# A change to a kernel

A Trainium2 kernel in Tile for eight cores. Each change is traced through the code before it is run; then its result is given, and at the end why.

## The inputs

From the reference program:

~~~python
kernel_name = 'mk_xattn_ffn_d1_seqx_r4_c67632'
~~~

The reference program's inputs, by name, type and shape, before any split over the cores:

~~~text
x: bfloat16 [8, 256, 512]
ctx_2048: bfloat16 [8, 256, 512]
L0_xattn_ssm_kernel: bfloat16 [32, 512]
L0_xattn_D: bfloat16 [32]
L0_ffn_w1: bfloat16 [2048, 512]
L0_ffn_b1: bfloat16 [2048]
L0_ffn_w2: bfloat16 [512, 2048]
L0_ffn_b2: bfloat16 [512]
~~~

## The kernel

This version passes the check below.

~~~python
from contextlib import ExitStack
from types import SimpleNamespace
import concourse.bass as bass
import concourse.tile as tile
from concourse import libnrt, masks, mybir
DT = mybir.dt
ALU = mybir.AluOpType
ACT = mybir.ActivationFunctionType
AX = mybir.AxisListType
N_CORES = 8
ALL = ("core_a", "core_b", "hbm")
def input_shard_spec():
    return {
        "x": (None, ALL, None),
        "ctx_2048": (None, ALL, None),
        "L0_xattn_ssm_kernel": (ALL, None),
        "L0_xattn_D": (ALL,),
        "L0_ffn_w1": (ALL, None),
        "L0_ffn_w2": (None, ALL),
    }
def kernel(tc: tile.TileContext, ins: dict, outs: list) -> None:
    nc = tc.nc
    x, ctx = ins["x"], ins["ctx_2048"]
    ker, dvec = ins["L0_xattn_ssm_kernel"], ins["L0_xattn_D"]
    w1, b1, w2, b2 = ins["L0_ffn_w1"], ins["L0_ffn_b1"], ins["L0_ffn_w2"], ins["L0_ffn_b2"]
    out = outs[0]
    bf, fp, hf = DT.bfloat16, DT.float32, DT.float16
    P, L, HID = 128, 512, 2048
    MAGIC = 1536.0
    TINY = 1e-28
    with (
        tc.sbuf_pool(name="const", bufs=1) as cp,
        tc.sbuf_pool(name="work", bufs=2) as wp,
        tc.tile_pool(name="dram", bufs=1, space=bass.MemoryType.DRAM) as dp,
        tc.psum_pool(name="ps_t", bufs=2) as ps_t,
        tc.psum_pool(name="ps_mm", bufs=2) as ps_mm,
        tc.psum_pool(name="ps_x", bufs=2) as ps_x,
        ExitStack() as head,
        ExitStack() as coll,
    ):
        head.enter_context(tc.manual_schedule())
        C = SimpleNamespace()
        A, B = 1, 0
        w1T = cp.tile([P, 8, 4, 256], bf, name="w1T")
        w2T = cp.tile([P, 8, 2, 512], bf, name="w2T")
        wst = cp.tile([P, 8, 2], fp, name="wst")
        gat = cp.tile([P, 2, 8, L], bf, name="gat")
        ctxn = cp.tile([P, 2, L], bf, name="ctxn")
        xn = cp.tile([P, 2, L], bf, name="xn")
        zk = cp.tile([1, 128], bf, name="zk")
        kpd = dp.tile([1, 256], bf, name="kpd")
        T = [cp.tile([P, 2, L], bf, name=f"T{t}") for t in range(2)]
        dB = cp.tile([P, 4], bf, name="dB")
        w1n = cp.tile([P, 2, L], bf, name="w1n")
        w2n = cp.tile([P, 4, 256], bf, name="w2n")
        b1r = cp.tile([P, HID], bf, name="b1r")
        b2r = cp.tile([P, L], bf, name="b2r")
        idb = cp.tile([P, P], bf, name="idb")
        idh = cp.tile([P, P], hf, name="idh")
        anti = cp.tile([P, P], bf, name="anti")
        ones = cp.tile([P, P], fp, name="ones")
        half = cp.tile([P, 1], fp, name="half")
        warm = cp.tile([P, 1], fp, name="warm")
        zz = cp.tile([P, L], bf, name="zz")
        iv2 = [cp.tile([P, P], bf, name=f"iv2{t}") for t in range(2)]
        kap = ker[:, :]
        def rows(src, t):
            return src[:, 16 * t : 16 * t + 16, :].rearrange("b c l -> c b l")
        nc.vector.memset(idb[:], 0.0)
        nc.vector.memset(half[:], -0.5)
        nc.vector.memset(zz[:], 0.0)
        nc.vector.memset(zk[:], 0.0)
        nc.sync.dma_start(out=ctxn[:, A, :], in_=rows(ctx, A))
        nc.scalar.dma_start(
            out=T[A][:], in_=bass.AP(kap.tensor, kap.offset + 2 * L - 127, [[1, P], [L, 2], [1, L]])
        )
        nc.sync.dma_start(out=dB[:], in_=dvec[:].partition_broadcast(P))
        nc.sync.dma_start(out=w1n[:], in_=w1[:, :].rearrange("(i p) d -> p i d", p=P))
        nc.scalar.activation(warm[:], half[:], ACT.Gelu)
        nc.gpsimd.affine_select(
            out=idb[:], in_=idb[:], compare_op=ALU.not_equal, fill=1.0, base=0,
            pattern=[[-1, P]], channel_multiplier=1,
        )
        nc.gpsimd.dma_start(out=xn[:, A, :], in_=rows(x, A))
        nc.gpsimd.dma_start(out=kpd[:, 128:256], in_=ker[0:1, 0:128])
        gf = gat[:].rearrange("p t r l -> p (t r l)").bitcast(fp)
        nc.gpsimd.memset(gf[:, 0:1536], 0.0)
        nc.scalar.copy(gf[:, 1536:3072], half[:].to_broadcast([P, 1536]))
        nc.sync.dma_start(out=w2n[:], in_=w2[:, :].rearrange("(i p) d -> p i d", p=P))
        nc.sync.dma_start(out=kpd[:, 0:128], in_=zk[:])
        nc.sync.dma_start(out=ctxn[:, B, :], in_=rows(ctx, B))
        nc.sync.dma_start(out=xn[:, B, :], in_=rows(x, B))
        nc.sync.dma_start(
            out=T[B][:, 1, :], in_=bass.AP(kap.tensor, kap.offset + L - 127, [[1, P], [1, L]])
        )
        nc.sync.dma_start(
            out=T[B][:, 0, 128:512], in_=bass.AP(kap.tensor, kap.offset + 1, [[1, P], [1, 384]])
        )
        nc.sync.dma_start(
            out=T[B][:, 0, 0:128], in_=bass.AP(kpd[:].tensor, kpd[:].offset + 1, [[1, P], [1, P]])
        )
        nc.vector.tensor_copy(idh[:], idb[:])
        ia = idb[:]
        nc.vector.tensor_copy(anti[:], bass.AP(ia.tensor, ia.offset + P - 1, [list(ia.ap[0]), [-1, P]]))
        nc.vector.memset(ones[:], 1.0)
        for t in range(2):
            nc.vector.memset(iv2[t][:], 0.0)
        nc.vector.memset(gf[:, 3072:4096], 0.0)
        def warmup(n):
            d = ps_x.tile([P, L], fp, name="dummy", tag="x1")
            for _ in range(n):
                nc.tensor.matmul(d[:], zz[:, 0:P], zz[:], start=True, stop=True)
        myw1 = cp.tile([P, 4, 256], bf, name="myw1")
        myw2 = cp.tile([P, 2, 512], bf, name="myw2")
        myst = cp.tile([P, 2], fp, name="myst")
        mys4 = cp.tile([P, 2, 2], fp, name="mys4")
        wmean = cp.tile([P, 2], fp, name="wmean")
        S = [{}, {}]
        x1s = [None, None]
        if True:
            def ctx_rev(t):
                cr = wp.tile([P, L], bf, name="cr")
                cb = ctxn[:, t, :]
                nc.vector.tensor_copy(cr[:], bass.AP(cb.tensor, cb.offset + L - 1, [list(cb.ap[0]), [-1, L]]))
                S[t]["cr"] = cr
            def ctx_tr(t):
                pk = ps_t.tile([P, 4, P], bf, name="pk", tag="pt")
                for m in range(4):
                    nc.tensor.transpose(pk[:, m, :], S[t]["cr"][:, (3 - m) * P : (4 - m) * P], idb[:])
                kx = wp.tile([P, 2, 4, 96], bf, name="kx")
                pkv = pk[:].rearrange("p m (h c) -> p h m c", h=2)
                nc.vector.tensor_copy(kx[:, :, :, 0:64], pkv)
                nc.scalar.copy(kx[:, :, :, 64:96], pkv[:, :, :, 0:32])
                S[t]["kx"] = kx
                S[t]["kv"] = wp.tile([P, 2, 4, 288], bf, name="kv")
            def kv_mul(t, m):
                kx, kv = S[t]["kx"], S[t]["kv"]
                if m == 4:
                    nc.vector.tensor_mul(kv[:, :, :, 256:288], kx[:, :, :, 0:32], kx[:, :, :, 32:64])
                    return
                kb = kx[:, 0, m, 0:64]
                pd = list(kb.ap[0])
                nc.vector.tensor_mul(
                    kv[:, :, m, 0:256].rearrange("p h (e c) -> p h e c", e=4),
                    bass.AP(kb.tensor, kb.offset, [pd, [384, 2], [0, 4], [1, 64]]),
                    bass.AP(kb.tensor, kb.offset, [pd, [384, 2], [8, 4], [1, 64]]),
                )
            def q_stats(t, st=None):
                mv = wp.tile([P, 2], fp, name="mv")
                rs = wp.tile([P, 1], fp, name="rs")
                if st is None:
                    st = wp.tile([P, 6], fp, name="st")
                    nc.vector.bn_stats(st[:], xn[:, t, :])
                nc.vector.bn_aggr(mv[:], st[:])
                nc.vector.tensor_scalar(rs[:], mv[:, 1:2], 1e-5, None, op0=ALU.add)
                nc.gpsimd.tensor_tensor(rs[:], rs[:], half[:], op=ALU.pow)
                S[t].update(mv=mv, rs=rs)
            def q_norm(t):
                qn = wp.tile([P, L], bf, name="qn")
                nc.vector.tensor_scalar(
                    qn[:], xn[:, t, :], S[t]["mv"][:, 0:1], S[t]["rs"][:], op0=ALU.subtract, op1=ALU.mult
                )
                S[t]["qn"] = qn
            def q_tr(t):
                pq = ps_t.tile([P, 4, P], bf, name="pq", tag="pt")
                for m in range(4):
                    nc.tensor.transpose(pq[:, m, :], S[t]["qn"][:, m * P : m * P + P], idb[:])
                S[t]["pq"] = pq
            def q_ext(t):
                qx = wp.tile([P, 4, 2, 128], bf, name="qx")
                pqv = S[t]["pq"][:].rearrange("p m (h c) -> p m h c", h=2)
                nc.vector.tensor_copy(qx[:, :, :, 0:64], pqv)
                nc.scalar.copy(qx[:, :, :, 64:120], pqv[:, :, :, 0:56])
                S[t]["qx"] = qx
            def t_mask(t):
                tv = T[t][:, :, 0:P]
                nc.gpsimd.affine_select(
                    out=tv, in_=tv, compare_op=ALU.is_ge, fill=0.0, base=-127,
                    pattern=[[0, 2], [1, P]], channel_multiplier=1,
                )
            def t_diag(t, eng):
                if eng is nc.vector:
                    for h in range(2):
                        eng.scalar_tensor_tensor(
                            T[t][:, h, 0:P], anti[:], dB[:, 2 * t + h : 2 * t + h + 1], T[t][:, h, 0:P],
                            op0=ALU.mult, op1=ALU.add,
                        )
                    return
                jd = wp.tile([P, 2, P], bf, name="jd")
                eng.tensor_mul(
                    jd[:],
                    anti[:].unsqueeze(1).to_broadcast([P, 2, P]),
                    dB[:, 2 * t : 2 * t + 2].unsqueeze(2).to_broadcast([P, 2, P]),
                )
                tv = T[t][:, :, 0:P]
                eng.tensor_add(tv, tv, jd[:])
            def conv(t, lb):
                kv = S[t]["kv"]
                y = ps_mm.tile([P, 2, 512], fp, name="y", tag="mm")
                for h in range(2):
                    for m in range(lb + 1):
                        d = lb - m
                        nc.tensor.matmul(
                            y[:, h, 0:288], T[t][:, h, P * d : P * d + P], kv[:, h, m, :],
                            start=(m == 0), stop=(m == lb),
                        )
                Y = wp.tile([P, 2, 5, 88], bf, name="Y", bufs=3)
                ye = y[:, :, 0:256].rearrange("p h (e c) -> p h e c", e=4)
                nc.scalar.copy(Y[:, :, 0:4, 24:88], ye)
                nc.scalar.copy(
                    Y[:, :, 4, 24:88].rearrange("p h (r c) -> p h r c", r=2),
                    y[:, :, 256:288].unsqueeze(2).to_broadcast([P, 2, 2, 32]),
                )
                nc.scalar.copy(Y[:, :, 1:4, 0:24], ye[:, :, 1:4, 40:64])
                S[t]["Y", lb] = Y
            def zmul(t, lb):
                Y, qx = S[t]["Y", lb], S[t]["qx"]
                Z = wp.tile([P, 8, 2, 64], bf, name="Z", bufs=3)
                qb, yb = qx[:, lb, 0, :], Y[:, 0, 0, :]
                qp, yp = list(qb.ap[0]), list(yb.ap[0])
                nc.vector.tensor_mul(
                    Z[:, 0:5, :, :],
                    bass.AP(yb.tensor, yb.offset + 24, [yp, [88, 5], [440, 2], [1, 64]]),
                    bass.AP(qb.tensor, qb.offset, [qp, [8, 5], [128, 2], [1, 64]]),
                )
                nc.vector.tensor_mul(
                    Z[:, 5:8, :, :],
                    bass.AP(yb.tensor, yb.offset + 88 + 16, [yp, [80, 3], [440, 2], [1, 64]]),
                    bass.AP(qb.tensor, qb.offset + 56, [qp, [-8, 3], [128, 2], [1, 64]]),
                )
                S[t]["Z", lb] = Z
            def dsum(t, lb):
                x1, Z = x1s[t], S[t]["Z", lb]
                xs = x1[:, lb * P : lb * P + P]
                for d in range(8):
                    nc.tensor.matmul(xs, Z[:, d, :, :], idb[:], start=(d == 0), stop=False)
                nc.tensor.matmul(xs, idb[:], xn[:, t, lb * P : lb * P + P], start=False, stop=True)
            def f_stats(t, part):
                lo, hi = ((0, 384), (384, 512))[part]
                s, x1 = S[t], x1s[t]
                if part == 0:
                    s["st2"] = wp.tile([P, 2, 6], fp, name="st2")
                    s["ext"] = wp.tile([P, 4], fp, name="ext")
                nc.vector.bn_stats(s["st2"][:, part, :], x1[:, lo:hi])
                nc.vector.tensor_reduce(s["ext"][:, 2 * part : 2 * part + 1], x1[:, lo:hi], axis=AX.X, op=ALU.max)
                if part == 1:
                    mv = wp.tile([P, 2], fp, name="mv2")
                    nc.vector.bn_aggr(mv[:], s["st2"][:])
                    kk = wp.tile([P, 1], fp, name="kk")
                    nc.vector.tensor_scalar(
                        kk[:], mv[:, 1:2], 512 * (1 + 1e-6), 512e-11, op0=ALU.mult, op1=ALU.add
                    )
                    nc.gpsimd.tensor_tensor(kk[:], kk[:], half[:], op=ALU.pow)
                    s.update(mv2=mv, kk=kk)
                nc.vector.tensor_reduce(
                    s["ext"][:, 2 * part + 1 : 2 * part + 2], x1[:, lo:hi], axis=AX.X, op=ALU.min
                )
            def f_scale(t):
                s = S[t]
                mv, kk = s["mv2"], s["kk"]
                nm = wp.tile([P, 1], fp, name="nm")
                nc.vector.tensor_scalar(nm[:], mv[:, 0:1], -1.0, None, op0=ALU.mult)
                dm = wp.tile([P, 4], fp, name="dm")
                nc.vector.tensor_scalar(dm[:], s["ext"][:], mv[:, 0:1], kk[:], op0=ALU.subtract, op1=ALU.mult)
                mc = wp.tile([P, 1], fp, name="mc")
                nc.vector.tensor_reduce(mc[:], dm[:], axis=AX.X, op=ALU.max, apply_absolute_value=True)
                nc.vector.tensor_scalar(mc[:], mc[:], 1e-5, 1.0 / 127, op0=ALU.max, op1=ALU.mult)
                rc = wp.tile([P, 1], fp, name="rc")
                nc.vector.reciprocal(rc[:], mc[:])
                sc = wp.tile([P, 1], fp, name="sc")
                nc.vector.tensor_mul(sc[:], rc[:], kk[:])
                bq = wp.tile([P, 1], fp, name="bq")
                nc.vector.tensor_scalar(bq[:], sc[:], nm[:], MAGIC, op0=ALU.mult, op1=ALU.add)
                s.update(mc=mc, sc=sc, bq=bq)
            def f_quant(t, act):
                s = S[t]
                q16 = wp.tile([P, L], hf, name="q16")
                if act:
                    nc.scalar.activation(q16[:], x1s[t][:], ACT.Identity, bias=s["bq"][:], scale=s["sc"][:])
                else:
                    nc.vector.tensor_scalar(q16[:], x1s[t][:], s["sc"][:], s["bq"][:], op0=ALU.mult, op1=ALU.add)
                s["q16"] = q16
            def f_tr(t):
                s = S[t]
                pq = ps_t.tile([P, 4, P], hf, name="pq2", tag="pt")
                for m in range(4):
                    nc.tensor.transpose(pq[:, m, :], s["q16"][:, m * P : m * P + P], idh[:])
                qT = wp.tile([P, 4, P], bf, name="qT")
                nc.vector.tensor_scalar(qT[:], pq[:], -MAGIC, None, op0=ALU.add)
                s["qT"] = qT
            def f_bias(t):
                s = S[t]
                de = wp.tile([P, 1], fp, name="de")
                nc.vector.tensor_mul(de[:], s["mc"][:], wmean[:, 0:1])
                iv = wp.tile([P, 1], fp, name="iv")
                nc.vector.reciprocal(iv[:], de[:])
                nc.vector.tensor_copy(iv2[t][:, 0:1], iv[:])
                nc.vector.tensor_tensor(iv2[t][:, 1:2], iv[:], iv2[t][:, 0:1], op=ALU.subtract)
                s["de"] = de
            def f_bias_tr(t):
                s = S[t]
                pv = ps_t.tile([P, P], bf, name="pv", tag="pt")
                nc.tensor.transpose(pv[:], iv2[t][:], idb[:])
                ivT = wp.tile([P, P], bf, name="ivT")
                nc.vector.tensor_copy(ivT[:], pv[:])
                s["ivT"] = ivT
            def f_res(t):
                xb = wp.tile([P, L], fp, name="xb")
                xc = wp.tile([P, L], fp, name="xc")
                nc.scalar.copy(xc[:], x1s[t][:])
                nc.gpsimd.tensor_add(xb[:], xc[:], b2r[:])
                S[t]["xb"] = xb
            def mm1(t, n, bias=True):
                s = S[t]
                if n == 0:
                    s["g"] = wp.tile([P, HID], bf, name="g")
                    s["ss4"] = wp.tile([P, 4], fp, name="ss4")
                if n % 2 == 0:
                    s["h"] = ps_mm.tile([P, 2, 512], fp, name="h", tag="mm")
                hh = s["h"][:, n % 2, :]
                for k in range(4):
                    nc.tensor.matmul(
                        hh, s["qT"][:, k, :], w1T[:, 2 * n : 2 * n + 2, k, :], start=(k == 0), stop=False
                    )
                if bias:
                    mm1b(t, n)
            def mm1b(t, n):
                s = S[t]
                hh = s["h"][:, n % 2, :]
                nc.tensor.matmul(hh, s["ivT"][:], b1r[:, n * 512 : n * 512 + 512], start=False, stop=True)
                gs = s["g"][:, n * 512 : n * 512 + 512]
                nc.scalar.activation(gs, hh, ACT.Gelu, scale=s["de"][:])
            def f_sq(t, n):
                s = S[t]
                sq = wp.tile([P, 512], bf, name="sq")
                nc.scalar.activation(
                    sq[:], s["g"][:, n * 512 : n * 512 + 512], ACT.Square, accum_out=s["ss4"][:, n : n + 1]
                )
            def f_max(t, n):
                s = S[t]
                gs = s["g"][:, n * 512 : n * 512 + 512]
                ab = wp.tile([P, 512], DT.uint16, name="ab")
                nc.vector.tensor_scalar(ab[:], gs.bitcast(DT.uint16), 0x7FFF, None, op0=ALU.bitwise_and)
                if n == 0:
                    s["fo"] = ab[:].bitcast(bf)
                else:
                    fo = wp.tile([P, 512], bf, name="fo")
                    nc.vector.tensor_tensor(fo[:], s["fo"], ab[:].bitcast(bf), op=ALU.max)
                    s["fo"] = fo[:]
            def f_max_end(t):
                s = S[t]
                f2 = wp.tile([P, 256], bf, name="f2")
                nc.vector.tensor_tensor(f2[:], s["fo"][:, 0:256], s["fo"][:, 256:512], op=ALU.max)
                am2 = wp.tile([P, 1], fp, name="am2")
                nc.vector.tensor_reduce(am2[:], f2[:], axis=AX.X, op=ALU.max)
                r2 = wp.tile([P, 1], fp, name="r2")
                nc.vector.tensor_scalar(
                    r2[:], am2[:], 1e-5 * (HID * 1e-6) ** 0.5, 1.0 / 127, op0=ALU.max, op1=ALU.mult
                )
                nc.vector.reciprocal(r2[:], r2[:])
                s.update(am2=am2, r2=r2)
                s["h16"] = wp.tile([P, HID], hf, name="h16")
            def f_hq(t, c):
                s = S[t]
                sl = slice(c * 1024, c * 1024 + 1024)
                nc.vector.tensor_scalar(
                    s["h16"][:, sl], s["g"][:, sl], s["r2"][:], MAGIC, op0=ALU.mult, op1=ALU.add
                )
            def f_d2(t):
                s = S[t]
                k2 = wp.tile([P, 1], fp, name="k2")
                nc.vector.tensor_reduce(k2[:], s["ss4"][:], axis=AX.X, op=ALU.add)
                nc.vector.tensor_scalar(k2[:], k2[:], HID * 1e-6, None, op0=ALU.add)
                nc.gpsimd.tensor_tensor(k2[:], k2[:], half[:], op=ALU.pow)
                s["k2"] = k2
            def f_d2b(t):
                s = S[t]
                m2 = wp.tile([P, 1], fp, name="m2")
                nc.vector.tensor_scalar(m2[:], s["am2"][:], s["k2"][:], 1e-5, op0=ALU.mult, op1=ALU.max)
                dd = wp.tile([P, 1], fp, name="dd")
                nc.vector.tensor_scalar(dd[:], m2[:], wmean[:, 1:2], 1.0 / 127, op0=ALU.mult, op1=ALU.mult)
                s["dd"] = dd
            def htrans(t, c):
                s = S[t]
                if c == 0:
                    s["hT"] = wp.tile([P, 16, P], bf, name="hT")
                ph = ps_t.tile([P, 4, P], hf, name="ph", tag="pt")
                for i in range(4):
                    m = 4 * c + i
                    nc.tensor.transpose(ph[:, i, :], s["h16"][:, m * P : m * P + P], idh[:])
                hs = s["hT"][:, 4 * c : 4 * c + 4, :]
                if c % 2 == 0:
                    nc.scalar.activation(hs, ph[:], ACT.Copy, bias=-MAGIC)
                else:
                    nc.vector.tensor_scalar(hs, ph[:], -MAGIC, None, op0=ALU.add)
            def mm2(t, lo, hi, ms):
                s = S[t]
                s["o"] = ps_mm.tile([P, 2, 512], fp, name="o", tag="mm")
                o = s["o"][:, 0, 0 : hi - lo]
                for m in ms:
                    nc.tensor.matmul(
                        o, s["hT"][:, m, :], w2T[:, m // 2, m % 2, lo:hi],
                        start=(m == 0), stop=(m == 15),
                    )
            def finish(t, lo, hi, sem):
                s = S[t]
                ob = wp.tile([P, hi - lo], bf, name="ob", bufs=3, tag="ob")
                nc.vector.scalar_tensor_tensor(
                    ob[:], s["o"][:, 0, 0 : hi - lo], s["dd"][:], s["xb"][:, lo:hi], op0=ALU.mult, op1=ALU.add
                )
                for arm in tc.SwitchCoreId([mybir.EngineType.Pool]):
                    me = arm.logical % 8
                    phys = [
                        libnrt.logical_to_physical_core_id(r, arm.node_id_4, trn_type="TRN2")
                        for r in range(arm.logical - me, arm.logical - me + 8)
                    ]
                    em = [libnrt.get_dma_mask_from_physical(ph, phys[0]) for ph in phys]
                    if me:
                        pa = libnrt.PhysicalAddress.from_phys(phys[0])
                        C.cc.remote_dma(
                            gat[:, t, me, lo:hi], ob[:], remote_sem=sem,
                            pid=pa.pnc, routing_id=arm.pa.rid, dma_engine_mask=em[me],
                        )
                    else:
                        n = sum(bin(mk).count("1") for mk in em[1:])
                        C.cc.wait_inc(sem, n, acquire=[gat[:, t, 1:8, lo:hi]])
                nc.scalar.dma_start(out=out[:, 16 * t : 16 * t + 16, lo:hi].rearrange("b c l -> c b l"), in_=ob[:])
                for r in range(1, 8):
                    c0 = 32 * r + 16 * t
                    eng = nc.gpsimd if r % 2 else nc.sync
                    eng.dma_start(out=out[:, c0 : c0 + 16, lo:hi].rearrange("b c l -> c b l"), in_=gat[:, t, r, lo:hi])
            def wtrans1(j):
                pt = ps_t.tile([P, 2, 256], bf, name="pt", tag="pt")
                for d in range(2):
                    for i in range(2):
                        nc.tensor.transpose(
                            pt[:, d, i * P : i * P + P], w1n[:, i, (2 * j + d) * P : (2 * j + d + 1) * P], idb[:]
                        )
                nc.scalar.activation(myw1[:, 2 * j : 2 * j + 2, :], pt[:], ACT.Sign)
            def send1():
                return C.cc.remote_dma_broadcast_einops(
                    w1T[:], myw1[:], remote_sem=C.sems[0], repeat="R p a b -> S p R a b"
                )
            def wabs(i, c):
                sv = (w1n, w2n)[i][:].rearrange("p a b -> p (a b)")
                asc = wp.tile([P, 512], bf, name="asc")
                nc.scalar.activation(
                    asc[:], sv[:, 512 * c : 512 * c + 512], ACT.Abs, accum_out=mys4[:, i, c : c + 1]
                )
            def wstat():
                pm = ps_t.tile([P, 4], fp, name="pm", tag="pt")
                nc.tensor.matmul(pm[:], ones[:], mys4[:].rearrange("p a b -> p (a b)"), start=True, stop=True)
                nc.vector.tensor_reduce(myst[:], pm[:].rearrange("p (a b) -> p a b", a=2), axis=AX.X, op=ALU.add)
                return C.cc.remote_dma_broadcast_einops(
                    wst[:], myst[:], remote_sem=C.sems[2], repeat="R p a -> S p R a"
                )
            def wmeans():
                nc.gpsimd.tensor_add(wst[:, 0:4, :], wst[:, 0:4, :], wst[:, 4:8, :])
                nc.gpsimd.tensor_add(wst[:, 0:2, :], wst[:, 0:2, :], wst[:, 2:4, :])
                nc.gpsimd.tensor_add(wst[:, 0, :], wst[:, 0, :], wst[:, 1, :])
                nc.gpsimd.tensor_scalar(wmean[:], wst[:, 0, :], 1.0 / (HID * L), TINY, op0=ALU.mult, op1=ALU.max)
            def wtrans2(i):
                pt = ps_t.tile([P, 512], bf, name="pt", tag="pt")
                for o in range(4):
                    nc.tensor.transpose(pt[:, o * P : o * P + P], w2n[:, o, i * P : i * P + P], idb[:])
                nc.scalar.activation(myw2[:, i, :], pt[:], ACT.Sign)
            def send2():
                return C.cc.remote_dma_broadcast_einops(
                    w2T[:], myw2[:], remote_sem=C.sems[1], repeat="R p a b -> S p R a b"
                )
            warmup(5)
            ctx_rev(A)
            ctx_tr(A)
            t_mask(A)
            t_diag(A, nc.gpsimd)
            stA = wp.tile([P, 6], fp, name="st")
            nc.vector.bn_stats(stA[:], xn[:, A, :])
            kv_mul(A, 4)
            q_stats(A, stA)
            warmup(4)
            kv_mul(A, 0)
            kv_mul(A, 1)
            C.cc = coll.enter_context(
                tc.collective(
                    replica_groups=[list(range(N_CORES))],
                    shared_outs=[w1T[:], w2T[:], wst[:], gat[:]],
                    sems=6,
                )
            )
            C.sems = C.cc.sems
            nc.gpsimd.memset(b1r[:].bitcast(fp), 0.0)
            conv(A, 0)
            q_norm(A)
            q_tr(A)
            q_ext(A)
            conv(A, 1)
            kv_mul(A, 2)
            zmul(A, 0)
            ctx_rev(B)
            stB = wp.tile([P, 6], fp, name="st")
            nc.vector.bn_stats(stB[:], xn[:, B, :])
            t_mask(B)
            t_diag(B, nc.gpsimd)
            head.close()
            actreg = ExitStack()
            actreg.enter_context(tc.manual_schedule(engines={mybir.EngineType.Activation, mybir.EngineType.Pool}))
            x1s[A] = ps_x.tile([P, L], fp, name="x1", tag="x1")
            x1s[B] = ps_x.tile([P, L], fp, name="x1", tag="x1")
            wtrans1(0)
            kv_mul(A, 3)
            conv(A, 2)
            wtrans1(1)
            i1 = send1()
            zmul(A, 1)
            dsum(A, 0)
            conv(A, 3)
            q_stats(B, stB)
            ctx_tr(B)
            wabs(0, 0)
            zmul(A, 2)
            dsum(A, 1)
            q_norm(B)
            q_tr(B)
            kv_mul(B, 0)
            kv_mul(B, 4)
            conv(B, 0)
            dsum(A, 2)
            zmul(A, 3)
            kv_mul(B, 1)
            q_ext(B)
            wabs(0, 1)
            conv(B, 1)
            dsum(A, 3)
            kv_mul(B, 2)
            zmul(B, 0)
            wabs(1, 0)
            conv(B, 2)
            kv_mul(B, 3)
            dsum(B, 0)
            zmul(B, 1)
            f_stats(A, 0)
            f_stats(A, 1)
            wabs(1, 1)
            conv(B, 3)
            dsum(B, 1)
            zmul(B, 2)
            f_scale(A)
            i3 = wstat()
            f_quant(A, True)
            dsum(B, 2)
            zmul(B, 3)
            f_tr(A)
            f_stats(B, 0)
            dsum(B, 3)
            f_stats(B, 1)
            C.cc.wait_inc(C.sems[2], i3, acquire=[wst[:]])
            wmeans()
            f_scale(B)
            f_bias(A)
            f_bias_tr(A)
            f_quant(B, True)
            wtrans2(0)
            wtrans2(1)
            nc.gpsimd.dma_start(out=b1r[0:2, :], in_=b1[:].partition_broadcast(2))
            nc.gpsimd.dma_start(out=b2r[:], in_=b2[:].partition_broadcast(P))
            i2 = send2()
            C.cc.wait_inc(C.sems[0], i1, acquire=[w1T[:]])
            C.cc.wait_inc(C.sems[1], i2, acquire=[w2T[:]])
            actreg.close()
            mm1(A, 0, False)
            mm1(A, 1, False)
            mm1b(A, 0)
            mm1b(A, 1)
            f_bias(B)
            f_sq(A, 0)
            f_sq(A, 1)
            f_max(A, 0)
            mm1(A, 2)
            f_sq(A, 2)
            f_tr(B)
            f_bias_tr(B)
            f_max(A, 1)
            mm1(A, 3)
            f_sq(A, 3)
            f_max(A, 2)
            f_max(A, 3)
            mm1(B, 0)
            f_sq(B, 0)
            f_max_end(A)
            f_hq(A, 0)
            f_hq(A, 1)
            mm1(B, 1)
            f_sq(B, 1)
            f_d2(A)
            f_max(B, 0)
            htrans(A, 0)
            htrans(A, 1)
            mm1(B, 2)
            f_sq(B, 2)
            f_max(B, 1)
            f_d2b(A)
            htrans(A, 2)
            htrans(A, 3)
            mm1(B, 3)
            f_sq(B, 3)
            f_max(B, 2)
            f_max(B, 3)
            f_max_end(B)
            f_hq(B, 0)
            f_hq(B, 1)
            f_res(A)
            mm2(A, 0, 512, range(16))
            f_d2(B)
            f_res(B)
            htrans(B, 0)
            htrans(B, 1)
            f_d2b(B)
            htrans(B, 2)
            htrans(B, 3)
            finish(A, 0, 512, C.sems[3])
            mm2(B, 0, 256, range(16))
            finish(B, 0, 256, C.sems[4])
            mm2(B, 256, 512, range(16))
            finish(B, 256, 512, C.sems[5])
            coll.close()
~~~

## The check

Each version is built for the chip and then run in the instruction-level simulator with its race detector on. The run must end, and the outputs must be finite and agree with the reference within bounds. A version can fail by a data race, a semaphore race, a deadlock, NaN or inf, wrong values, a read of memory that it has not written, or a refusal by the build. The simulator fills memory that was never written with NaN and refuses most reads of bytes that still belong to an earlier tile. Tile gives a tile its slot at its first write; tiles of one tag take their slots in the order in which the code first writes them, while other ready work may be reordered; a deadlock over slots is found when the kernel is built. The race detector takes semaphore waits and drains, with what follows from them, as order. Queue order serves between TensorE's matmuls and transposes, except in the row-tile case below; on another engine it does not order a compute instruction's write after an earlier compute instruction's read, whatever the distance. It also counts as data races, when nothing orders them, two engines on one PSUM bank and 32-partition quadrant, reads included; two matmuls from different row tiles of one tiling mode into one bank and quadrant; and two Pool instructions in which different Q7 cores both read or both write the same 16 partitions, the cores being counted from each operand's start partition. A wait on an engine's compute instruction covers its earlier compute instructions. Most reads of SBUF or PSUM bytes last written under another tensor's name are refused, padding included.

## Change 1, to the kernel above

~~~diff
--- before.py
+++ after.py
@@ -27,7 +27,8 @@
     bf, fp, hf = DT.bfloat16, DT.float32, DT.float16
     P, L, HID = 128, 512, 2048
     MAGIC = 1536.0
-    TINY = 1e-28
+    FL = 1e-5 / 127
+    TINY = 1e-28 * FL
     with (
         tc.sbuf_pool(name="const", bufs=1) as cp,
         tc.sbuf_pool(name="work", bufs=2) as wp,
@@ -60,6 +61,9 @@
         anti = cp.tile([P, P], bf, name="anti")
         ones = cp.tile([P, P], fp, name="ones")
         half = cp.tile([P, 1], fp, name="half")
+        plush = cp.tile([P, 1], fp, name="plush")
+        mone = cp.tile([P, 1], fp, name="mone")
+        magic = cp.tile([P, 1], fp, name="magic")
         warm = cp.tile([P, 1], fp, name="warm")
         zz = cp.tile([P, L], bf, name="zz")
         iv2 = [cp.tile([P, P], bf, name=f"iv2{t}") for t in range(2)]
@@ -102,7 +106,10 @@
         nc.vector.tensor_copy(idh[:], idb[:])
         ia = idb[:]
         nc.vector.tensor_copy(anti[:], bass.AP(ia.tensor, ia.offset + P - 1, [list(ia.ap[0]), [-1, P]]))
-        nc.vector.memset(ones[:], 1.0)
+        nc.vector.memset(ones[:], FL / (HID * L))
+        nc.vector.memset(plush[:], 0.5)
+        nc.vector.memset(mone[:], -1.0)
+        nc.vector.memset(magic[:], MAGIC)
         for t in range(2):
             nc.vector.memset(iv2[t][:], 0.0)
         nc.vector.memset(gf[:, 3072:4096], 0.0)
@@ -114,14 +121,14 @@
         myw2 = cp.tile([P, 2, 512], bf, name="myw2")
         myst = cp.tile([P, 2], fp, name="myst")
         mys4 = cp.tile([P, 2, 2], fp, name="mys4")
-        wmean = cp.tile([P, 2], fp, name="wmean")
+        wmean = cp.tile([P, 3], fp, name="wmean")
         S = [{}, {}]
         x1s = [None, None]
         if True:
-            def ctx_rev(t):
+            def ctx_rev(t, eng=nc.vector):
                 cr = wp.tile([P, L], bf, name="cr")
                 cb = ctxn[:, t, :]
-                nc.vector.tensor_copy(cr[:], bass.AP(cb.tensor, cb.offset + L - 1, [list(cb.ap[0]), [-1, L]]))
+                eng.tensor_copy(cr[:], bass.AP(cb.tensor, cb.offset + L - 1, [list(cb.ap[0]), [-1, L]]))
                 S[t]["cr"] = cr
             def ctx_tr(t):
                 pk = ps_t.tile([P, 4, P], bf, name="pk", tag="pt")
@@ -133,14 +140,14 @@
                 nc.scalar.copy(kx[:, :, :, 64:96], pkv[:, :, :, 0:32])
                 S[t]["kx"] = kx
                 S[t]["kv"] = wp.tile([P, 2, 4, 288], bf, name="kv")
-            def kv_mul(t, m):
+            def kv_mul(t, m, eng=nc.vector):
                 kx, kv = S[t]["kx"], S[t]["kv"]
                 if m == 4:
-                    nc.vector.tensor_mul(kv[:, :, :, 256:288], kx[:, :, :, 0:32], kx[:, :, :, 32:64])
+                    eng.tensor_mul(kv[:, :, :, 256:288], kx[:, :, :, 0:32], kx[:, :, :, 32:64])
                     return
                 kb = kx[:, 0, m, 0:64]
                 pd = list(kb.ap[0])
-                nc.vector.tensor_mul(
+                eng.tensor_mul(
                     kv[:, :, m, 0:256].rearrange("p h (e c) -> p h e c", e=4),
                     bass.AP(kb.tensor, kb.offset, [pd, [384, 2], [0, 4], [1, 64]]),
                     bass.AP(kb.tensor, kb.offset, [pd, [384, 2], [8, 4], [1, 64]]),
@@ -235,50 +242,35 @@
                 for d in range(8):
                     nc.tensor.matmul(xs, Z[:, d, :, :], idb[:], start=(d == 0), stop=False)
                 nc.tensor.matmul(xs, idb[:], xn[:, t, lb * P : lb * P + P], start=False, stop=True)
-            def f_stats(t, part):
-                lo, hi = ((0, 384), (384, 512))[part]
+            def f_stats(t):
                 s, x1 = S[t], x1s[t]
-                if part == 0:
-                    s["st2"] = wp.tile([P, 2, 6], fp, name="st2")
-                    s["ext"] = wp.tile([P, 4], fp, name="ext")
-                nc.vector.bn_stats(s["st2"][:, part, :], x1[:, lo:hi])
-                nc.vector.tensor_reduce(s["ext"][:, 2 * part : 2 * part + 1], x1[:, lo:hi], axis=AX.X, op=ALU.max)
-                if part == 1:
-                    mv = wp.tile([P, 2], fp, name="mv2")
-                    nc.vector.bn_aggr(mv[:], s["st2"][:])
-                    kk = wp.tile([P, 1], fp, name="kk")
-                    nc.vector.tensor_scalar(
-                        kk[:], mv[:, 1:2], 512 * (1 + 1e-6), 512e-11, op0=ALU.mult, op1=ALU.add
-                    )
-                    nc.gpsimd.tensor_tensor(kk[:], kk[:], half[:], op=ALU.pow)
-                    s.update(mv2=mv, kk=kk)
-                nc.vector.tensor_reduce(
-                    s["ext"][:, 2 * part + 1 : 2 * part + 2], x1[:, lo:hi], axis=AX.X, op=ALU.min
-                )
+                st = wp.tile([P, 6], fp, name="st2")
+                mv = wp.tile([P, 2], fp, name="mv2")
+                ik = wp.tile([P, 1], fp, name="ik")
+                xc = wp.tile([P, L], fp, name="xc")
+                nc.vector.bn_stats(st[:], x1[:])
+                nc.vector.bn_aggr(mv[:], st[:])
+                nc.vector.tensor_scalar(
+                    ik[:], mv[:, 1:2], FL * FL * 512 * (1 + 1e-6), FL * FL * 512e-11, op0=ALU.mult, op1=ALU.add
+                )
+                nc.scalar.activation(xc[:], x1[:], ACT.Identity, bias=mv[:, 0:1], scale=-1.0)
+                nc.gpsimd.tensor_tensor(ik[:], ik[:], plush[:], op=ALU.pow)
+                s.update(mv2=mv, ik=ik, xc=xc)
             def f_scale(t):
                 s = S[t]
-                mv, kk = s["mv2"], s["kk"]
-                nm = wp.tile([P, 1], fp, name="nm")
-                nc.vector.tensor_scalar(nm[:], mv[:, 0:1], -1.0, None, op0=ALU.mult)
-                dm = wp.tile([P, 4], fp, name="dm")
-                nc.vector.tensor_scalar(dm[:], s["ext"][:], mv[:, 0:1], kk[:], op0=ALU.subtract, op1=ALU.mult)
-                mc = wp.tile([P, 1], fp, name="mc")
-                nc.vector.tensor_reduce(mc[:], dm[:], axis=AX.X, op=ALU.max, apply_absolute_value=True)
-                nc.vector.tensor_scalar(mc[:], mc[:], 1e-5, 1.0 / 127, op0=ALU.max, op1=ALU.mult)
+                am = wp.tile([P, 1], fp, name="am")
+                nc.vector.tensor_reduce(am[:], s["xc"][:], axis=AX.X, op=ALU.max, apply_absolute_value=True)
+                nc.vector.tensor_scalar(am[:], am[:], 1.0 / 127, s["ik"][:], op0=ALU.mult, op1=ALU.max)
                 rc = wp.tile([P, 1], fp, name="rc")
-                nc.vector.reciprocal(rc[:], mc[:])
-                sc = wp.tile([P, 1], fp, name="sc")
-                nc.vector.tensor_mul(sc[:], rc[:], kk[:])
-                bq = wp.tile([P, 1], fp, name="bq")
-                nc.vector.tensor_scalar(bq[:], sc[:], nm[:], MAGIC, op0=ALU.mult, op1=ALU.add)
-                s.update(mc=mc, sc=sc, bq=bq)
+                nc.vector.reciprocal(rc[:], am[:])
+                s["rc"] = rc
             def f_quant(t, act):
                 s = S[t]
                 q16 = wp.tile([P, L], hf, name="q16")
                 if act:
-                    nc.scalar.activation(q16[:], x1s[t][:], ACT.Identity, bias=s["bq"][:], scale=s["sc"][:])
+                    nc.scalar.activation(q16[:], s["xc"][:], ACT.Identity, bias=magic[:], scale=s["rc"][:])
                 else:
-                    nc.vector.tensor_scalar(q16[:], x1s[t][:], s["sc"][:], s["bq"][:], op0=ALU.mult, op1=ALU.add)
+                    nc.vector.tensor_scalar(q16[:], s["xc"][:], s["rc"][:], MAGIC, op0=ALU.mult, op1=ALU.add)
                 s["q16"] = q16
             def f_tr(t):
                 s = S[t]
@@ -286,16 +278,19 @@
                 for m in range(4):
                     nc.tensor.transpose(pq[:, m, :], s["q16"][:, m * P : m * P + P], idh[:])
                 qT = wp.tile([P, 4, P], bf, name="qT")
-                nc.vector.tensor_scalar(qT[:], pq[:], -MAGIC, None, op0=ALU.add)
+                if t == A:
+                    nc.scalar.activation(qT[:], pq[:], ACT.Copy, bias=-MAGIC)
+                else:
+                    nc.vector.tensor_scalar(qT[:], pq[:], -MAGIC, None, op0=ALU.add)
                 s["qT"] = qT
             def f_bias(t):
                 s = S[t]
+                iv = wp.tile([P, 1], fp, name="iv")
                 de = wp.tile([P, 1], fp, name="de")
-                nc.vector.tensor_mul(de[:], s["mc"][:], wmean[:, 0:1])
-                iv = wp.tile([P, 1], fp, name="iv")
-                nc.vector.reciprocal(iv[:], de[:])
-                nc.vector.tensor_copy(iv2[t][:, 0:1], iv[:])
-                nc.vector.tensor_tensor(iv2[t][:, 1:2], iv[:], iv2[t][:, 0:1], op=ALU.subtract)
+                nc.gpsimd.tensor_scalar(iv[:], s["ik"][:], s["rc"][:], wmean[:, 2:3], op0=ALU.mult, op1=ALU.mult)
+                nc.gpsimd.tensor_copy(iv2[t][:, 0:1], iv[:])
+                nc.gpsimd.tensor_tensor(iv2[t][:, 1:2], iv[:], iv2[t][:, 0:1], op=ALU.subtract)
+                nc.gpsimd.tensor_tensor(de[:], iv[:], mone[:], op=ALU.pow)
                 s["de"] = de
             def f_bias_tr(t):
                 s = S[t]
@@ -305,16 +300,17 @@
                 nc.vector.tensor_copy(ivT[:], pv[:])
                 s["ivT"] = ivT
             def f_res(t):
+                s = S[t]
+                xa = wp.tile([P, L], fp, name="xa")
                 xb = wp.tile([P, L], fp, name="xb")
-                xc = wp.tile([P, L], fp, name="xc")
-                nc.scalar.copy(xc[:], x1s[t][:])
-                nc.gpsimd.tensor_add(xb[:], xc[:], b2r[:])
-                S[t]["xb"] = xb
+                nc.gpsimd.tensor_scalar(xa[:], s["xc"][:], s["mv2"][:, 0:1], None, op0=ALU.subtract)
+                nc.gpsimd.tensor_tensor(xb[:], b2r[:], xa[:], op=ALU.subtract)
+                s["xb"] = xb
             def mm1(t, n, bias=True):
                 s = S[t]
                 if n == 0:
                     s["g"] = wp.tile([P, HID], bf, name="g")
-                    s["ss4"] = wp.tile([P, 4], fp, name="ss4")
+                    s["ss4"] = wp.tile([P, 2], fp, name="ss4")
                 if n % 2 == 0:
                     s["h"] = ps_mm.tile([P, 2, 512], fp, name="h", tag="mm")
                 hh = s["h"][:, n % 2, :]
@@ -332,9 +328,9 @@
                 nc.scalar.activation(gs, hh, ACT.Gelu, scale=s["de"][:])
             def f_sq(t, n):
                 s = S[t]
-                sq = wp.tile([P, 512], bf, name="sq")
+                sq = wp.tile([P, 1024], bf, name="sq")
                 nc.scalar.activation(
-                    sq[:], s["g"][:, n * 512 : n * 512 + 512], ACT.Square, accum_out=s["ss4"][:, n : n + 1]
+                    sq[:], s["g"][:, n * 1024 : n * 1024 + 1024], ACT.Square, accum_out=s["ss4"][:, n : n + 1]
                 )
             def f_max(t, n):
                 s = S[t]
@@ -378,7 +374,7 @@
                 m2 = wp.tile([P, 1], fp, name="m2")
                 nc.vector.tensor_scalar(m2[:], s["am2"][:], s["k2"][:], 1e-5, op0=ALU.mult, op1=ALU.max)
                 dd = wp.tile([P, 1], fp, name="dd")
-                nc.vector.tensor_scalar(dd[:], m2[:], wmean[:, 1:2], 1.0 / 127, op0=ALU.mult, op1=ALU.mult)
+                nc.vector.tensor_scalar(dd[:], m2[:], wmean[:, 1:2], 1.0 / (127 * FL), op0=ALU.mult, op1=ALU.mult)
                 s["dd"] = dd
             def htrans(t, c):
                 s = S[t]
@@ -395,8 +391,9 @@
                     nc.vector.tensor_scalar(hs, ph[:], -MAGIC, None, op0=ALU.add)
             def mm2(t, lo, hi, ms):
                 s = S[t]
-                s["o"] = ps_mm.tile([P, 2, 512], fp, name="o", tag="mm")
-                o = s["o"][:, 0, 0 : hi - lo]
+                if ms[0] == 0:
+                    s["o"] = ps_x.tile([P, 512], fp, name="o", tag="x1")
+                o = s["o"][:, 0 : hi - lo]
                 for m in ms:
                     nc.tensor.matmul(
                         o, s["hT"][:, m, :], w2T[:, m // 2, m % 2, lo:hi],
@@ -406,7 +403,7 @@
                 s = S[t]
                 ob = wp.tile([P, hi - lo], bf, name="ob", bufs=3, tag="ob")
                 nc.vector.scalar_tensor_tensor(
-                    ob[:], s["o"][:, 0, 0 : hi - lo], s["dd"][:], s["xb"][:, lo:hi], op0=ALU.mult, op1=ALU.add
+                    ob[:], s["o"][:, 0 : hi - lo], s["dd"][:], s["xb"][:, lo:hi], op0=ALU.mult, op1=ALU.add
                 )
                 for arm in tc.SwitchCoreId([mybir.EngineType.Pool]):
                     me = arm.logical % 8
@@ -436,7 +433,7 @@
                         nc.tensor.transpose(
                             pt[:, d, i * P : i * P + P], w1n[:, i, (2 * j + d) * P : (2 * j + d + 1) * P], idb[:]
                         )
-                nc.scalar.activation(myw1[:, 2 * j : 2 * j + 2, :], pt[:], ACT.Sign)
+                nc.scalar.activation(myw1[:, 2 * j : 2 * j + 2, :], pt[:], ACT.Sign, scale=-1.0)
             def send1():
                 return C.cc.remote_dma_broadcast_einops(
                     w1T[:], myw1[:], remote_sem=C.sems[0], repeat="R p a b -> S p R a b"
@@ -448,17 +445,19 @@
                     asc[:], sv[:, 512 * c : 512 * c + 512], ACT.Abs, accum_out=mys4[:, i, c : c + 1]
                 )
             def wstat():
-                pm = ps_t.tile([P, 4], fp, name="pm", tag="pt")
-                nc.tensor.matmul(pm[:], ones[:], mys4[:].rearrange("p a b -> p (a b)"), start=True, stop=True)
-                nc.vector.tensor_reduce(myst[:], pm[:].rearrange("p (a b) -> p a b", a=2), axis=AX.X, op=ALU.add)
+                pm = ps_t.tile([P, 2], fp, name="pm", tag="pt")
+                for c in range(2):
+                    nc.tensor.matmul(pm[:], ones[:], mys4[:, :, c], start=(c == 0), stop=(c == 1))
+                nc.scalar.copy(myst[:], pm[:])
                 return C.cc.remote_dma_broadcast_einops(
                     wst[:], myst[:], remote_sem=C.sems[2], repeat="R p a -> S p R a"
                 )
             def wmeans():
                 nc.gpsimd.tensor_add(wst[:, 0:4, :], wst[:, 0:4, :], wst[:, 4:8, :])
                 nc.gpsimd.tensor_add(wst[:, 0:2, :], wst[:, 0:2, :], wst[:, 2:4, :])
-                nc.gpsimd.tensor_add(wst[:, 0, :], wst[:, 0, :], wst[:, 1, :])
-                nc.gpsimd.tensor_scalar(wmean[:], wst[:, 0, :], 1.0 / (HID * L), TINY, op0=ALU.mult, op1=ALU.max)
+                nc.gpsimd.tensor_scalar(wst[:, 0, :], wst[:, 0, :], TINY, None, op0=ALU.max)
+                nc.gpsimd.tensor_add(wmean[:, 0:2], wst[:, 0, :], wst[:, 1, :])
+                nc.gpsimd.tensor_tensor(wmean[:, 2:3], wmean[:, 0:1], mone[:], op=ALU.pow)
             def wtrans2(i):
                 pt = ps_t.tile([P, 512], bf, name="pt", tag="pt")
                 for o in range(4):
@@ -489,6 +488,8 @@
             )
             C.sems = C.cc.sems
             nc.gpsimd.memset(b1r[:].bitcast(fp), 0.0)
+            wabs(0, 0)
+            wabs(0, 1)
             conv(A, 0)
             q_norm(A)
             q_tr(A)
@@ -511,12 +512,13 @@
             conv(A, 2)
             wtrans1(1)
             i1 = send1()
+            nc.sync.dma_start(out=b1r[0:2, :], in_=b1[:].partition_broadcast(2))
+            nc.sync.dma_start(out=b2r[:], in_=b2[:].partition_broadcast(P))
             zmul(A, 1)
             dsum(A, 0)
             conv(A, 3)
             q_stats(B, stB)
             ctx_tr(B)
-            wabs(0, 0)
             zmul(A, 2)
             dsum(A, 1)
             q_norm(B)
@@ -527,99 +529,96 @@
             dsum(A, 2)
             zmul(A, 3)
             kv_mul(B, 1)
+            kv_mul(B, 2, nc.gpsimd)
+            kv_mul(B, 3, nc.gpsimd)
             q_ext(B)
-            wabs(0, 1)
             conv(B, 1)
             dsum(A, 3)
-            kv_mul(B, 2)
             zmul(B, 0)
             wabs(1, 0)
+            f_stats(A)
             conv(B, 2)
-            kv_mul(B, 3)
             dsum(B, 0)
+            wabs(1, 1)
+            f_scale(A)
             zmul(B, 1)
-            f_stats(A, 0)
-            f_stats(A, 1)
-            wabs(1, 1)
+            f_quant(A, True)
             conv(B, 3)
+            i3 = wstat()
             dsum(B, 1)
+            f_tr(A)
             zmul(B, 2)
-            f_scale(A)
-            i3 = wstat()
-            f_quant(A, True)
+            wtrans2(0)
+            wtrans2(1)
+            i2 = send2()
             dsum(B, 2)
             zmul(B, 3)
-            f_tr(A)
-            f_stats(B, 0)
+            actreg.enter_context(tc.manual_schedule(engines={mybir.EngineType.PE}))
             dsum(B, 3)
-            f_stats(B, 1)
+            C.cc.wait_inc(C.sems[0], i1, acquire=[w1T[:]])
+            C.cc.wait_inc(C.sems[1], i2, acquire=[w2T[:]])
             C.cc.wait_inc(C.sems[2], i3, acquire=[wst[:]])
+            f_stats(B)
+            mm1(A, 0, False)
+            mm1(A, 1, False)
+            f_scale(B)
             wmeans()
-            f_scale(B)
             f_bias(A)
             f_bias_tr(A)
             f_quant(B, True)
-            wtrans2(0)
-            wtrans2(1)
-            nc.gpsimd.dma_start(out=b1r[0:2, :], in_=b1[:].partition_broadcast(2))
-            nc.gpsimd.dma_start(out=b2r[:], in_=b2[:].partition_broadcast(P))
-            i2 = send2()
-            C.cc.wait_inc(C.sems[0], i1, acquire=[w1T[:]])
-            C.cc.wait_inc(C.sems[1], i2, acquire=[w2T[:]])
-            actreg.close()
-            mm1(A, 0, False)
-            mm1(A, 1, False)
+            mm1(A, 2, False)
             mm1b(A, 0)
             mm1b(A, 1)
             f_bias(B)
-            f_sq(A, 0)
-            f_sq(A, 1)
-            f_max(A, 0)
-            mm1(A, 2)
-            f_sq(A, 2)
+            f_res(A)
+            f_res(B)
             f_tr(B)
             f_bias_tr(B)
+            actreg.close()
+            preg = ExitStack()
+            preg.enter_context(tc.manual_schedule(engines={mybir.EngineType.PE}))
+            f_sq(A, 0)
+            f_max(A, 0)
             f_max(A, 1)
+            mm1b(A, 2)
+            f_max(A, 2)
             mm1(A, 3)
-            f_sq(A, 3)
-            f_max(A, 2)
             f_max(A, 3)
-            mm1(B, 0)
-            f_sq(B, 0)
             f_max_end(A)
             f_hq(A, 0)
             f_hq(A, 1)
+            mm1(B, 0)
+            f_sq(A, 1)
+            f_max(B, 0)
+            f_d2(A)
             mm1(B, 1)
-            f_sq(B, 1)
-            f_d2(A)
-            f_max(B, 0)
+            f_sq(B, 0)
+            f_max(B, 1)
             htrans(A, 0)
+            mm1(B, 2)
+            f_max(B, 2)
             htrans(A, 1)
-            mm1(B, 2)
-            f_sq(B, 2)
-            f_max(B, 1)
+            htrans(A, 2)
             f_d2b(A)
-            htrans(A, 2)
+            mm1(B, 3)
+            f_max(B, 3)
             htrans(A, 3)
-            mm1(B, 3)
-            f_sq(B, 3)
-            f_max(B, 2)
-            f_max(B, 3)
             f_max_end(B)
             f_hq(B, 0)
             f_hq(B, 1)
-            f_res(A)
-            mm2(A, 0, 512, range(16))
+            mm2(A, 0, 512, range(12))
+            f_sq(B, 1)
             f_d2(B)
-            f_res(B)
             htrans(B, 0)
             htrans(B, 1)
-            f_d2b(B)
+            mm2(A, 0, 512, range(12, 16))
+            finish(A, 0, 512, C.sems[3])
             htrans(B, 2)
             htrans(B, 3)
-            finish(A, 0, 512, C.sems[3])
+            f_d2b(B)
             mm2(B, 0, 256, range(16))
             finish(B, 0, 256, C.sems[4])
             mm2(B, 256, 512, range(16))
             finish(B, 256, 512, C.sems[5])
+            preg.close()
             coll.close()
~~~

### Trace

1. The diff in order.
 - Constants: `FL`, a rescaled `TINY`.
 - New const tiles `plush`, `mone`, `magic`, [P,1] fp32. `ones` now holds FL/(HID*L). `wmean` has 3 columns.
 - `ctx_rev` and `kv_mul` take an engine.
 - `f_stats`/`f_scale` rebuilt around `xc` = mean - x; `f_quant` reads `xc`. `f_tr` puts A on ScalarE.
 - `f_bias` moves to Pool. `f_res` uses `xa`. `ss4` is [P,2]; `f_sq` covers 1024 columns.
 - `mm2` takes `o` from `ps_x`, tag `x1`, and can be split.
 - Signs of w1 flipped; `wstat` is two matmuls; `wmeans` is reworked.
 - Call order: bias DMAs earlier on sync, the three waits earlier, PE put under manual schedule, and `mm1(A, 2, False)` placed before `mm1b(A, 0)`.

2. Does the quantisation algebra hold? Before, kk = (512(1+1e-6)var + 512e-11)^-0.5 and the scale was 127/max(dmax, 1e-5/kk). Now `ik` = FL/kk and `am` = max(dmax/127, FL/kk), so `rc` is that same scale. `xc` is negated, and `ACT.Sign, scale=-1.0` negates w1, so the products keep their sign. It closes.

3. `f_bias`: iv = ik·rc/wmean0 with wmean0 = FL·mean|w|, that is 1/(kk·am·mean), the old 1/de. `de` = iv^-1. `dd` divides by 127·FL, removing FL from wmean column 1. The smallest wmean0 is about 7.9e-36 and its inverse 1.3e35, both normal fp32 values. It closes.

4. New tiles: `plush`, `mone` and `magic` are memset on VectorE before use. `wmean[:, 2:3]` is written in `wmeans`, which is called before `f_bias(A)`. Pool operands (`ik`, `rc`, `iv`, `xc`, `mv2`, `b2r`) are all in SBUF, as the Trainium skill requires since GpSimd cannot reach PSUM; `f_stats` reads PSUM through VectorE and ScalarE only. Operands start at partition 0, so core k keeps the same partitions. It closes.

5. `wstat`: `mys4[:, :, c]` is [P,2] for c=0,1. The first has start=True, the second accumulates in the same columns. All four `wabs` calls precede it. `f_res`: xa = (mean - x) - mean = -x, xb = b2r + x. Both close.

6. `f_sq(A, 0)` reads g[0:1024], after `mm1b(A, 0)` and `mm1b(A, 1)` in the code; `f_sq(A, 1)` follows `mm1(A, 3)`; B likewise. Both columns of `ss4` are written before `f_d2`. The ranges are right.

7. `mm2` on tag `x1`: `ps_x` has 2 slots of one bank. First writes run dummy, dummy, x1 A, x1 B, o A, o B, o B. o A needs x1 A released; its readers are `bn_stats` and the `xc` activation, long past. The third `o` needs `finish(A)`'s read of the first, which precedes it. With `range(12, 16)`, `ms[0]` is 12, so no new tile is made. PSUM totals 2 + 4 + 2 = 8 banks. It closes.

8. Waits: `i1`, `i3`, `i2` are all issued before the three `wait_inc` calls, and nothing before those sends needs the waits. PE's `mm1(A, 0, False)` depends on `w1T` only. No cycle is visible.

9. Which tile does `mm1b` use after the reorder? `mm1` has `if n % 2 == 0: s["h"] = ps_mm.tile([P, 2, 512], fp, name="h", tag="mm")`, and `mm1b` has `hh = s["h"][:, n % 2, :]`. Neither is changed. By hand for A:
 - `mm1(A, 0, False)`: s["h"] = H0; four matmuls into H0[:,0,:].
 - `mm1(A, 1, False)`: H0[:,1,:].
 - `mm1(A, 2, False)`: n % 2 == 0, so s["h"] = H1; four matmuls into H1[:,0,:].
 - `mm1b(A, 0)`: hh = H1[:,0,:], not H0. Bias 0 is added to chunk 2's sums and Gelu goes to g[0:512].
 - `mm1b(A, 1)`: hh = H1[:,1,:], which no matmul of H1 has written. The matmul has start=False.
 In the old order `mm1(A, 2)` came after both `mm1b` calls, so H0 was still current. Here H0 is never read.

10. What is in H1[:,1,:] at that moment? Tag `mm` has 2 slots; its first writes are eight `y` tiles (A lb 0..3, B lb 0..3), then H0 and H1. H0 takes the slot of conv(B,2) and H1 that of conv(B,3). Each half is 512 fp32, one 2 KiB bank. conv(B,3) wrote `y[:, 1, 0:288]` in the second bank; its start=True matmul cleared that bank's bits and set those of columns 0..287. H1's own start=True matmuls hit the first bank only, and the skill's PSUM page says a first matmul clears only the bank of its output.

11. Does the start=False matmul therefore read? The same page says it adds where the bit is set and overwrites where clear. In columns 0..287 the bits are set, so it adds onto conv(B,3)'s `y`, bytes still belonging to the earlier tile. Columns 288..511 are overwritten. The check refuses such a read. Were it let through, g[0:1024] would be wrong anyway.

12. Could PE order rescue it? PE is under manual schedule there, and `mm1(A, 3)`, which would start the bank, follows later. The tile choice is fixed in Python, so every schedule has it.

13. Forecast: the certain fault is `mm1b(A, 1)` accumulating in an unwritten half of H1 over another tile's sums. `mm1b(A, 0)` produces finite wrong numbers. The stale read is met first; wrong values are the second possibility.

Verdict before the run: it reads memory that it has not written, or goes out of bounds (chance of passing: 3 in 100).

### Result

The version read memory that it had not written, or went out of bounds.

~~~text
concourse.bass_interp.WorkerFailure: Worker process crashed during simulation: 2 (exit code 1), 3 (exit code 1), 4 (exit code 1), 5 (exit code 1), 6 (exit code 1), 7 (exit code 1), 8 (exit code 1)
Worker 2 raised RuntimeError: Attempt to read data for psum tensor h_558 (id: 25) accessed memory that's potentially conflicting with
- y_440 (line 206, id: 18)
(The other workers' errors are in this exception's `raised`, and on stderr.)
~~~

## Trying a fix

Step 9 found it: the message's h_558 is H1, and y_440 is the `y` of step 10. `mm1(A, 2, False)` before `mm1b(A, 0)` set it off. A repair has to give each `mm1b` its own pair's tile; keying by `n // 2` keeps the new order.

~~~diff
--- before.py
+++ after.py
@@ -313,6 +313,6 @@
                     s["ss4"] = wp.tile([P, 2], fp, name="ss4")
                 if n % 2 == 0:
-                    s["h"] = ps_mm.tile([P, 2, 512], fp, name="h", tag="mm")
-                hh = s["h"][:, n % 2, :]
+                    s["h", n // 2] = ps_mm.tile([P, 2, 512], fp, name="h", tag="mm")
+                hh = s["h", n // 2][:, n % 2, :]
                 for k in range(4):
                     nc.tensor.matmul(
@@ -323,5 +323,5 @@
             def mm1b(t, n):
                 s = S[t]
-                hh = s["h"][:, n % 2, :]
+                hh = s["h", n // 2][:, n % 2, :]
                 nc.tensor.matmul(hh, s["ivT"][:], b1r[:, n * 512 : n * 512 + 512], start=False, stop=True)
                 gs = s["g"][:, n * 512 : n * 512 + 512]
~~~

`mm1b(A, 0)` and `mm1b(A, 1)` now close the two banks of H0, and `mm1b(A, 2)` closes the first bank of H1. Both tiles are live together, which the two slots of tag `mm` allow; the next `h`, of `mm1(B, 0)`, comes after H0's Gelu reads in the code. No tile is added. What remains is a fault in the later FFN part or in the rescaled arithmetic that the early stop hid; the recount finds none. Chance of passing: 88 in 100.

The patched version passed the check.

The run confirms that keying the tile by `n // 2` clears the refusal and that the outputs agree with the reference; the patched version was not run on a chip. The patch cures the fault, adds no order and gives up no part of the change. Moving `mm1(A, 2, False)` below `mm1b(A, 1)` would be another place, at the cost of the changed call order. The two hunks were tested only together.

## Why change 1 failed

The deciding rule, refusal of bytes that still belong to an earlier tile, comes from the check and the message. Every other half of an `h` tile is first written by a `start=True` matmul. In the first kernel these lines were protected by calling `mm1b(A, 0)` and `mm1b(A, 1)` before `mm1(A, 2)`.

A chip would be harmed (not run): per the Trainium skill's PSUM page a matmul without `first_mm` adds where the bit is set, here onto stale `y`.

The trace in hindsight. The forecast was right. Steps 9 to 11 decided it. Step 8 is false in "depends on `w1T` only": the matmul also reads `s["qT"]` and needs H0's slot free. Step 9's "H0 is never read" is too wide: the matmuls for k = 1 to 3 accumulate into it; it is never evacuated. Step 10's slot of conv(B,3) rests on the two slots alternating, which is likely by count, and the message gives no lb for its `y` tile. The result settles that the accumulating read is refused. The second fault, `mm1b(A, 0)` adding to chunk 2's sums, is absent from the patched version, which finds H0 under `n // 2`.

To carry over. When a change moves a call that finishes a PSUM group past one that allocates the next tile under the same Python key, work out which tile the key holds at each call and whether that half was already started.
